# A change to a kernel

A Trainium2 kernel in raw Bass. Each change is traced through the code before it is run; then its result is given, and at the end why.

## The inputs

From the reference program:

~~~python
kernel_name = 'mk_perceiver_d2_seqx_r4_4dc64f'
~~~

The reference program's inputs, by name, type and shape:

~~~text
x: float32 [16, 64, 256]
ctx_1024: float32 [16, 1601, 256]
L0_xattn_Wq: float32 [256, 256]
L0_xattn_bq: float32 [256]
L0_xattn_Wk: float32 [256, 256]
L0_xattn_bk: float32 [256]
L0_xattn_Wv: float32 [256, 256]
L0_xattn_bv: float32 [256]
L0_attn_in_proj_w: float32 [1024, 256]
L0_attn_in_proj_b: float32 [1024]
L0_attn_conv_w: float32 [512, 1, 4]
L0_attn_conv_b: float32 [512]
L0_attn_x_proj_w: float32 [48, 512]
L0_attn_dt_proj_w: float32 [512, 16]
L0_attn_dt_proj_b: float32 [512]
L0_attn_A_log: float32 [512, 16]
L0_attn_D_param: float32 [512]
L0_attn_out_proj_w: float32 [256, 512]
L0_attn_out_proj_b: float32 [256]
L0_ffn_W_fc: float32 [1024, 256]
L0_ffn_W_proj: float32 [256, 1024]
L1_xattn_Wq: float32 [256, 256]
L1_xattn_bq: float32 [256]
L1_xattn_Wk: float32 [256, 256]
L1_xattn_bk: float32 [256]
L1_xattn_Wv: float32 [256, 256]
L1_xattn_bv: float32 [256]
L1_xattn_Wo: float32 [256, 256]
L1_xattn_bo: float32 [256]
L1_attn_Wq: float32 [256, 256]
L1_attn_bq: float32 [256]
L1_attn_Wk: float32 [256, 256]
L1_attn_bk: float32 [256]
L1_attn_Wv: float32 [256, 256]
L1_attn_bv: float32 [256]
L1_attn_Wo: float32 [256, 256]
L1_attn_bo: float32 [256]
L1_attn_Wtq: float32 [2, 256]
L1_attn_btq: float32 [2]
L1_attn_Wfq: float32 [256, 2]
L1_attn_bfq: float32 [256]
L1_ffn_gate_w: float32 [256, 8]
L1_ffn_gate_b: float32 [8]
L1_ffn_w1: float32 [8, 256, 256]
L1_ffn_b1: float32 [8, 256]
L1_ffn_w2: float32 [8, 256, 256]
L1_ffn_b2: float32 [8, 256]
~~~

## The kernel

This version passes the check below. Parts that the changes do not touch are left out, as marked.

~~~python
from contextlib import ExitStack
import numpy as np
import concourse.bass as bass
from concourse import mybir
F32 = mybir.dt.float32
F32R = mybir.dt.float32r
U32 = mybir.dt.uint32
ALU = mybir.AluOpType
ACT = mybir.ActivationFunctionType
AX = mybir.AxisListType
P = 128
B, L, D = 16, 64, 256
LK = 1601
TOK = B * L
TILES = TOK // P
KD = D // P
# ... lines 17 to 25 stand in the diff
FF = 1024
FM = FF // P
H, DH = 16, 16
HG = P // DH
DV = DH + 1
E, TOPK = 8, 2
# ... lines 32 to 38 left out
ROWV = {n: i for i, n in enumerate(("bv0", "outb", "bq4", "bk4", "bv4", "bo4", "bv5", "bo5", "bfq"))}
NROWS = len(ROWV)
class Names:
    pass
def tools(nc, ctx):
    def sb(name, shape, dt=F32):
        return ctx.enter_context(nc.sbuf_tensor(name, shape, dt))
    def ps(name, shape=(P, HALF), dt=F32):
        return ctx.enter_context(nc.psum_tensor(name, list(shape), dt))
    def sem(name):
        return ctx.enter_context(nc.semaphore(name))
    return sb, ps, sem
def col(k, name, i=0):
    a, _ = COLS[name]
# ... lines 53 to 55 left out
def layer_norm(nc, k, tag, loads=None, split=None):
    with ExitStack() as ctx:
        sb, ps, sem = tools(nc, ctx)
# ... lines 59 to 66 left out
        s_tp = sem(f"{tag}_tp_done")
        s_ev = sem(f"{tag}_ev")
        block = ctx.enter_context(nc.Block())
# ... lines 70 to 72 left out
        def _(e):
# ... lines 74 to 85 left out
            e.tensor_scalar(veps[:, :], mv[:, :, 1], EPS, None, ALU.add).then_inc(s_dve, 1)
            e.wait_ge(s_sd, 1)
            e.reciprocal(rstd[:, :], sd[:, :]).then_inc(s_dve, 1)
# ... lines 89 to 99 left out
        def _(e):
            e.wait_ge(s_dve, 3 if tag == "ln0" else 2)
            e.activation(sd[:, :], veps[:, :], ACT.Sqrt).then_inc(s_sd, 1)
            for t in range(TILES):
                e.wait_ge(s_tp, t + 1)
# ... lines 105 to 111 left out
        def _(e):
            if tag == "ln0":
                e.wait_ge(k.s_const, k.n_ident)
            for t in range(TILES):
# ... lines 116 to 118 left out
                for c in range(KD):
                    i = e.transpose(tp[t % 4][:, c * P:(c + 1) * P], k.xn[:, t, c * P:(c + 1) * P],
                                    k.ident[:, :])
                i.then_inc(s_tp, 1)
def tile_stats(e, k, t):
# ... lines 124 to 154 stand in the diff
        O = ps("O")
        X = ps("X")
        s_pp = sem("a_pp")
# ... lines 158 to 164 stand in the diff
        s_ex = sem("a_ex")
        s_tp = sem("a_tp")
        s_te = sem("a_te")
        s_pv = sem("a_pv")
        s_ri = sem("a_ri")
        s_on = sem("a_on")
        s_ot = sem("a_ot")
        s_oe = sem("a_oe")
        s_wv = sem("a_wv")
        s_xa = sem("a_xa")
# ... lines 175 to 206 stand in the diff
            def project(half):
                for n in range(4 * half, 4 * half + 4):
                    part, m, h = pblocks[n]
                    if n >= 2:
                        e.wait_ge(s_pe, n if n % 4 == 2 else n - 1)
                    w, src = ((k.wq0, k.xT), (k.wk0T, qT))[part]
                    for c in range(KD):
                        i = e.matmul(tps[n % 2][:, :], w[:, c, m * P:(m + 1) * P],
                                     src[:, c, h * HALF:(h + 1) * HALF], start=c == 0, stop=c == 1)
                    i.then_inc(s_pp, 1)
                if half:
                    e.wait_ge(s_q0, 1)
                for t in range(4 * half, 4 * half + 4):
                    for c in range(KD):
# ... lines 221 to 285 stand in the diff
                for n in range(4 * half, 4 * half + 4):
                    part, m, h = pblocks[n]
                    e.wait_ge(s_pp, n + 1)
                    if part == 0:
                        e.activation(qT[:, m, h * HALF:(h + 1) * HALF], tps[n % 2][:, :], ACT.Identity,
                                     bias=col(k, "bq0", m)).then_inc(s_pe, 1)
# ... lines 292 to 379 stand in the diff
        BH = HALF // L
        xpad = [sb(f"xpad{r}", [P, BH, L + KC - 1]) for r in range(2)]
        acc = [sb(f"acc{r}", [P, BH, L]) for r in range(2)]
        expA = sb("expA", [P, CH * DS])
        dtr = sb("dtr", [DTR, TOK])
        bc = sb("bc", [64, TOK])
# ... lines 386 to 404 left out
        block = ctx.enter_context(nc.Block())
        xblocks = [(c, h) for h in range(2) for c in range(CH)]
        @block.tensor
        def _(e):
            e.wait_ge(k.s_w2, k.n_w2)
            def project(n):
                if n >= 4:
                    e.wait_ge(s_xp, min(n - 3, 8))
                    if n - 3 > 8:
                        e.wait_ge(s_rs, n - 3 - 8)
                c, h = xblocks[n % 8]
                for kt in range(KD):
                    i = e.matmul(zp[n % 4][:, :], k.w_in[:, kt, (n // 8 * CH + c) * P:(n // 8 * CH + c + 1) * P],
                                 k.xT[:, kt, h * HALF:(h + 1) * HALF], start=kt == 0, stop=kt == 1)
                i.then_inc(s_in, 1)
            def x_proj(h):
                e.wait_ge(s_u, CH * (h + 1))
# ... lines 422 to 440 left out
        def _(e):
            def gate(n):
                c, h = xblocks[n]
                e.wait_ge(s_in, 8 + n + 1)
                e.activation(m.sres[:, c, h * HALF:(h + 1) * HALF], zp[n % 4][:, :], ACT.Silu,
                             bias=col(k, "inb", CH + c)).then_inc(s_rs, 1)
# ... lines 447 to 452 left out
            for n, (c, h) in enumerate(xblocks):
# ... lines 454 to 456 left out
                e.activation(xpad[n % 2][:, :, KC - 1:], zp[n % 4][:, :].rearrange("p (b l) -> p b l", l=L),
                             ACT.Identity, bias=col(k, "inb", c)).then_inc(s_xp, 1)
# ... lines 459 to 469 left out
            e.wait_ge(s_az, 2 * CH)
            e.activation(m.delta[:, :, :], m.delta[:, :, :], ACT.Exp, scale=-1.0).then_inc(s_ez, 1)
            a0, aw = COLS["alog"]
            e.activation(expA[:, :], k.cols[:, a0:a0 + aw], ACT.Exp).then_inc(s_a, 1)
            e.wait_ge(s_ez, 1)
            for h in range(2):
                e.activation(halves[h], halves[h], ACT.Ln, bias=1.0).then_inc(s_lz, 1)
# ... lines 477 to 481 left out
        def _(e):
# ... lines 483 to 485 left out
            def convolve(n):
# ... lines 487 to 490 left out
                for j in range(KC):
                    tap = col(k, "convw", c * KC + j)
                    if j == 0:
                        e.tensor_scalar(acc[r][:, :, :], xpad[r][:, :, 0:L], tap, col(k, "convb", c),
                                        ALU.mult, ALU.add).then_inc(s_cv, 1)
                    else:
                        e.wait_ge(s_cv, 4 * n + j)
                        e.scalar_tensor_tensor(acc[r][:, :, :], xpad[r][:, :, j:j + L], tap, acc[r][:, :, :],
                                               ALU.mult, ALU.add).then_inc(s_cv, 1)
# ... lines 500 to 504 left out
            def positive(h):
                for n in range(CH * h, CH * (h + 1)):
                    e.wait_ge(s_dt, n + 1)
                    e.wait_ge(s_az, n + 1)
                    e.tensor_scalar(m.du[:, n % CH, h * HALF:(h + 1) * HALF], dq[n % 2][:, :],
                                    col(k, "dtb", n % CH), 0.0, ALU.add, ALU.max).then_inc(s_rz, 1)
            def deltas(h):
                hs = slice(h * HALF, (h + 1) * HALF)
                e.wait_ge(s_rz, CH * (h + 1))
                e.wait_ge(s_lz, h + 1)
                for c in range(CH):
                    e.tensor_tensor(m.delta[:, c, hs], m.delta[:, c, hs], m.du[:, c, hs], ALU.add
                                    ).then_inc(s_dl, 1)
                if h == 1:
                    for c in range(1, CH):
                        e.wait_ge(s_dl, CH + c + 1)
# ... lines 521 to 524 left out
            for n in range(6, 8):
                convolve(n)
            positive(0)
            keep_rows(1)
# ... lines 529 to 535 stand in the diff
            deltas(1)
        @block.gpsimd
        def _(e):
            for n, (c, h) in enumerate(xblocks[:5]):
                hs = slice(h * HALF, (h + 1) * HALF)
                e.wait_ge(s_dl, n + 1)
                e.tensor_tensor(m.du[:, c, hs], m.delta[:, c, hs], m.u[:, c, hs], ALU.mult)
        @block.sync
        def _(e):
            e.wait_ge(s_xe, 2)
            e.dma_start(m.bc_dram, bc[32:64, :]).then_inc(s_bc, 16)
            e.wait_ge(s_bc, 16)
            load_state(e, m, 0, m.Bb[0], 0, m.s_bl[0])
            for q in range(2):
                load_state(e, m, q, m.Cb[q], DS, m.s_cl[q])
def load_state(e, m, n, buf, row, s):
    src = m.bc_dram[row + n:row + n + 1, :] if isinstance(n, int) else m.bc_dram[bass.ds(n + row, 1), :]
    e.dma_start(buf, src.to_broadcast([P, TOK])).then_inc(s, 16)
def mamba_scan(nc, k, m):
    with ExitStack() as ctx:
        sb, ps, sem = tools(nc, ctx)
# ... lines 557 to 569 left out
        s_xa = sem("n_xa")
        block = ctx.enter_context(nc.Block())
# ... lines 572 to 580 left out
        def _(e):
            load_state(e, m, 1, Bb[1], 0, s_bl[1])
            with e.Fori(1, DS // 2) as j:
                for q in range(2):
                    e.wait_ge(s_bu, j * (2 * CH) + (q - 1) * CH)
                    load_state(e, m, j * 2 + q, Bb[q], 0, s_bl[q])
                    e.wait_ge(s_hc, j * (2 * CH) + (q - 1) * CH)
                    load_state(e, m, j * 2 + q, Cb[q], DS, s_cl[q])
        @block.scalar
        def _(e):
            def body(n, q, c, s):
                by_batch = lambda a: a.rearrange("p (b l) -> p b l", l=L)[:, :, 1:L]
                e.wait_ge(s_h, s + 3)
                e.activation(by_batch(A[c % 2]), by_batch(m.delta[:, c, :]), ACT.Exp,
                             scale=m.negA[:, c, :][:, bass.ds(n, 1)]).then_inc(s_A, 1)
            steps(e, body)
        @block.gpsimd
        def _(e):
            def body(n, q, c, s):
                if c == 0:
                    e.wait_ge(s_bl[q], n * 8 + (16 - 8 * q))
                e.wait_ge(s_h, s + 1)
                e.tensor_tensor(dbu[c % ND][:, :], m.du[:, c, :], Bb[q], ALU.mult).then_inc(s_bu, 1)
            steps(e, body)
# ... lines 605 to 669 left out
        sb, ps, sem = tools(nc, ctx)
# ... lines 671 to 688 left out
        block = ctx.enter_context(nc.Block())
# ... lines 690 to 787 left out
def windowed_attention(nc, k):
    with ExitStack() as ctx:
        sb, _, _ = tools(nc, ctx)
        qT = sb("q4T", [P, TILES, KD, P])
# ... lines 792 to 794 left out
def windowed_projections(nc, k, qT, kT):
    with ExitStack() as ctx:
        sb, ps, sem = tools(nc, ctx)
# ... lines 798 to 802 left out
        TQ = [ps(f"TQ{i}") for i in range(2)]
# ... lines 804 to 810 left out
        with nc.Block() as block:
            @block.tensor
            def _(e):
                e.wait_ge(k.s_w4, k.n_w4)
                def turn(t):
                    e.wait_ge(s_rt, t + 1)
                    if t >= 2:
                        e.wait_ge(s_qe, t - 1)
                    for c in range(2 * KD):
                        i = e.transpose(TQ[t % 2][:, c * P:(c + 1) * P],
                                        rot[t % NR][:, c * HG:(c + 1) * HG, :].rearrange("p h d -> p (h d)"),
                                        k.ident[:, :])
                    i.then_inc(s_tq, 1)
                def project(t):
                    if t >= 4:
                        e.wait_ge(s_b, t - 3)
                    for c in range(KD):
                        i = e.matmul(Q[t % 4][:, 0:D], k.xT[:, c, t * P:(t + 1) * P], k.w4[0][:, c, :],
                                     start=c == 0, stop=c == 1)
                    i.then_inc(s_pj, 1)
# ... lines 831 to 837 left out
            def _(e):
                for t in range(TILES):
                    e.wait_ge(s_tq, t + 1)
                    src = TQ[t % 2][:, :].rearrange("p (c n) -> p c n", n=P)
                    e.activation(qT[:, t, :, :], src[:, 0:KD, :], ACT.Copy)
                    e.activation(kT[:, t, :, :], src[:, KD:2 * KD, :], ACT.Copy).then_inc(s_qe, 1)
            @block.gpsimd
            def _(e):
                e.wait_ge(k.s_w4, k.n_w4)
                for t in range(TILES):
                    e.wait_ge(s_b, t + 1)
                    if t >= NR:
                        e.wait_ge(s_rt, t - NR + 1)
                    hd = DH // 2
                    sn = [k.trig[:, 1, i * hd:(i + 1) * hd].unsqueeze(1).to_broadcast([P, 2 * H, hd]) for i in range(2)]
                    e.tensor_tensor(t2[t % NR][:, :, 0:hd], k.qkb[:, t, :, hd:DH], sn[0], ALU.mult)
                    e.tensor_tensor(t2[t % NR][:, :, hd:DH], k.qkb[:, t, :, 0:hd], sn[1], ALU.mult).then_inc(s_sn, 1)
            @block.vector
            def _(e):
                e.wait_ge(k.s_w4, k.n_w4)
                bias = rowvec(k, "bq4").rearrange("p (h d) -> p h d", d=DH)
                def queries(t):
                    e.wait_ge(s_pj, t + 1)
                    e.tensor_tensor(k.qkb[:, t, 0:H, :], Q[t % 4][:, 0:D].rearrange("p (h d) -> p h d", d=DH), bias,
                                    ALU.add).then_inc(s_b, 1)
# ... lines 863 to 887 left out
    scale = float(DH) ** -0.5
    with ExitStack() as ctx:
        sb, ps, sem = tools(nc, ctx)
        qs = [sb(f"hqs{i}", [P, KD, P]) for i in range(2)]
        kb = [sb(f"hkb{i}", [P, 2, KD, HG * L]) for i in range(2)]
        mx = [sb(f"hmx{i}", [P, H]) for i in range(2)]
        sm = [sb(f"hsm{i}", [P, H, L]) for i in range(2)]
        pb = [sb(f"hpb{i}", [P, H, L]) for i in range(2)]
        pT = sb("hpT", [P, H // 2, P])
        v2 = [sb(f"hv2{i}", [P, H // 2, 2, 2, DV]) for i in range(2)]
        ri = sb("hri", [P, H])
        on = [sb(f"hon{i}", [P, D]) for i in range(2)]
        onT = sb("honT", [P, KD, P])
        S = ps("hS", [P, 2 * HALF])
        TP = [ps(f"hTP{i}") for i in range(2)]
        O = ps("hO")
        X = ps("hX")
        s_z = sem("h_z")
        s_v2 = sem("h_v2")
        s_qs = sem("h_qs")
        s_sc = sem("h_sc")
        s_mk = sem("h_mk")
        s_mx = sem("h_mx")
        s_sm = sem("h_sm")
        s_ex = sem("h_ex")
        s_tp = sem("h_tp")
        s_te = sem("h_te")
        s_pv = sem("h_pv")
        s_ri = sem("h_ri")
        s_on = sem("h_on")
        s_ot = sem("h_ot")
        s_oe = sem("h_oe")
        s_wo = sem("h_wo")
        s_xa = sem("h_xa")
        block = ctx.enter_context(nc.Block())
        def pipeline(e, sub):
            for i in range(4):
                sub(i, i % 2, i - 2, i - 3, lambda t: t >= 0)
            with e.Fori(2, TILES // 2) as j:
                for r in range(2):
                    sub(j * 2 + r, r, j * 2 + (r - 2), j * 2 + (r - 3), lambda t: True)
            for i in range(TILES, TILES + 3):
                sub(i, i % 2, i - 2, i - 3, lambda t: t < TILES)
# ... lines 931 to 1050 left out
def phase_attention(nc, k):
    scale = 1.0 / float(D) ** 0.5
    n_pairs = float(L * L)
    with ExitStack() as ctx:
        sb, ps, sem = tools(nc, ctx)
        qT = sb("q5T", [P, KD, TOK])
# ... lines 1057 to 1065 left out
        rowsum, mean, rowsq, var, std, thr, mx, tot = (small[:, i, :] for i in range(8))
# ... lines 1067 to 1071 left out
        pT = sb("p5T", [P, TILES, P])
# ... lines 1073 to 1078 left out
        bias = sb("bias5", [P, D])
        BK = [ps(f"BK{i}") for i in range(8)]
        s_pe = sem("p_pe")
# ... lines 1082 to 1084 left out
        block = ctx.enter_context(nc.Block())
# ... lines 1086 to 1116 left out
            def project(n):
                w, m, h = n // 4, n // 2 % 2, n % 2
                if n >= 4:
                    ac(("qk", n - 4))
                for c in range(KD):
                    i = e.matmul(BK[n % 4][:, :], k.w5[w][:, c, m * P:(m + 1) * P],
                                 k.xT[:, c, h * HALF:(h + 1) * HALF], start=c == 0, stop=c == 1)
                done(i, ("qk", n))
# ... lines 1125 to 1191 left out
        def _(e):
# ... lines 1193 to 1223 left out
            for g in range(4):
                pe(("cT", g))
                src = BK[4 + g][:, :].rearrange("p (u c n) -> p c u n", u=2, c=KD)
                dst = cnT[:, :, 2 * g * P:(2 * g + 2) * P].rearrange("p c (u n) -> p c u n", u=2)
                done(e.activation(dst, src, ACT.Copy), ("cT", g))
        @block.gpsimd
        def _(e):
            e.memset(pb[:, :, :], 0.0).then_inc(s_z, 1)
            e.memset(k.one[:, :], 1.0).then_inc(s_z, 1)
            e.wait_ge(s_z, 2)
            for x in range(2):
                split_expert(e, k, x, x, 0)
        @block.sync
        def _(e):
            for x in range(2):
                load_expert(e, k, x, x)
        @block.vector
        def _(e):
# ... lines 1242 to 1293 left out
            chain(e.tensor_scalar(ok[:, :, :], ok[:, :, :], -NEG, NEG, ALU.mult, ALU.add), "add")
# ... lines 1295 to 1298 left out
            done(e.tensor_tensor(sm[:, :, :], sm[:, :, :], wide(mx), ALU.subtract), "sub")
            ac("exp")
            for b in range(2):
                rows = slice(64 * b, 64 * b + 64)
# ... lines 1303 to 1306 left out
            done(e.tensor_copy(pT[:, 0:4, :], BK[4][:, :].rearrange("p (t n) -> p t n", n=P)), ("pT", 0))
# ... lines 1308 to 1324 left out
def load_expert(e, k, x, r):
    for i in range(2):
        src = k.w_experts[i][x] if isinstance(x, int) else k.w_experts[i][bass.ds(x, 1)].squeeze(0)
# ... lines 1328 to 1337 left out
def experts(nc, k, out):
    with ExitStack() as ctx:
        sb, ps, sem = tools(nc, ctx)
# ... lines 1341 to 1363 left out
        block = ctx.enter_context(nc.Block())
# ... lines 1365 to 1374 left out
        def _(e):
            with e.Fori(1, E // 2) as j:
                for r in range(2):
                    e.wait_ge(k.s_ws, j * 4 + (2 * r - 2))
                    load_expert(e, k, j * 2 + r, r)
            tiles = out.rearrange("b l d -> (b l) d").rearrange("(t p) d -> p t d", p=P)
            for g in range(4):
                e.wait_ge(s_a, 4 * E + g + 1)
                e.dma_start(tiles[:, 2 * g:2 * g + 2, :], k.x[:, 2 * g:2 * g + 2, :]).then_inc(s_out, 16)
            e.wait_ge(s_out, 64)
# ... lines 1385 to 1457 left out
        def _(e):
            a0, _ = COLS["b1"]
            def body(x, r, j):
                e.wait_ge(s_r, x * 4 + 1)
                src = slice(x * 2 + a0, x * 2 + a0 + 2) if isinstance(x, int) else bass.ds(x * 2 + a0, 2)
                e.tensor_copy(b1[r][:, :], k.cols[:, src]).then_inc(s_b1, 1)
                if not isinstance(x, int):
                    e.wait_ge(s_o, j * 8 + (4 * r - 3))
                    split_expert(e, k, x, r, j)
            per_expert(e, body)
        @block.vector
        def _(e):
# ... lines 1470 to 1499 left out
            def shares():
                for g in range(4):
                    e.wait_ge(s_g, 3 + g)
                    x = k.x[:, 2 * g:2 * g + 2, :].rearrange("p t d -> p (t d)")
                    e.tensor_tensor(x, x, OB[g][:, :], ALU.add).then_inc(s_a, 1)
# ... lines 1505 to 1522 left out
def perceiver(nc, t, out):
    with ExitStack() as ctx:
        sb, ps, sem = tools(nc, ctx)
        k = Names()
        k.ctx, k.ctxT = t["ctx"], t["ctxT"]
        k.x = sb("x", [P, TILES, D])
        k.xn = sb("xn", [P, TILES, D])
        k.xT = sb("xT", [P, KD, TOK])
        k.ident = sb("ident", [P, P])
        k.cols = sb("cols", [P, NCOLS])
        k.rows = sb("rows", [P, NROWS, D])
        k.bc_dram = nc.dram_tensor("bc_rows", (2 * DS, TOK), F32, kind="Internal").ap()
        k.trig = sb("trig", [P, 2, DH])
# ... lines 1536 to 1540 left out
        k.iota8 = sb("iota8", [P, E])
        k.stats = sb("stats", [P, TILES, 6])
        k.wtq = sb("wtq", [P, KD, 2])
        k.wfq = sb("wfq", [2, D])
        k.btq = sb("btq", [P, 2])
        k.wg = sb("wg", [P, KD, E])
        k.gateb = sb("gateb", [P, E])
        k.b2 = sb("b2", [E, D])
        k.s_w5, k.s_w6 = sem("s_w5"), sem("s_w6")
        k.n_w5 = 16 * 7
        k.n_w6 = 16 * 3
        k.s_w3, k.s_w4 = sem("s_w3"), sem("s_w4")
        k.n_w3 = 32
# ... lines 1554 to 1596 stand in the diff
                e.tensor_scalar(k.masked[:, :], k.causal[:, :], -NEG, NEG, ALU.mult, ALU.add)
            @block.gpsimd
            def _(e):
                n = 0
                def chain(ins):
                    nonlocal n
                    n += 1
                    ins.then_inc(k.s_const, 1)
                    e.wait_ge(k.s_const, n)
# ... lines 1606 to 1611 stand in the diff
                for b in range(2):
                    keep(k.causal[64 * b:64 * b + 64, :], ALU.is_ge, 0.0, 0, [[-1, L]], 1)
                chain(e.memset(k.own_head[:, :], 1.0))
# ... lines 1615 to 1618 left out
                    keep(k.diag64[64 * b:64 * b + 64, :], ALU.not_equal, 1.0, 0, [[-1, L]], 1)
                chain(e.memset(k.same_batch[:, :], 0.0))
                for b in range(2):
# ... lines 1622 to 1655 stand in the diff
                    e.dma_start(k.w4[i][:, :, :], t[f"w4{i}"].rearrange("(c p) n -> p c n", p=P)).then_inc(k.s_w4, 16)
                for i in range(4):
                    e.dma_start(k.w5[i][:, :, :], t[f"w5{i}"].rearrange("(c p) n -> p c n", p=P)).then_inc(k.s_w5, 16)
                for c in range(KD):
                    e.dma_start(k.c0T[:, c, :].rearrange("p (b n) -> p b n", n=L),
                                t["ctxT"][:, c * P:(c + 1) * P, 0:L].rearrange("b p n -> p b n")).then_inc(k.s_w4, 16)
        layer_norm(nc, k, "ln1", late_weights)
        with ExitStack() as mctx:
            sb, _, _ = tools(nc, mctx)
            m = Names()
            m.bc_dram = k.bc_dram
            m.u, m.sres, m.delta, m.du = (sb(n, [P, CH, TOK]) for n in ("u", "sres", "delta", "du"))
            m.diagD = sb("diagD", [P, CH, P])
            m.negA = sb("negA", [P, CH, DS])
            m.Bb = [sb("Bb0", [P, TOK])[:, :], k.w_in[:, 0, :]]
            m.Cb = [sb(f"Cb{i}", [P, TOK])[:, :] for i in range(2)]
            m.s_bl = [sem(f"n_bl{i}") for i in range(2)]
# ... lines 1673 to 1679 stand in the diff
            k.qkb = sb("qkb", [P, TILES, 2 * H, DH])
            k.vx = sb("vx", [P, TILES, H, DV])
            k.vs = sb("vs", [P, TILES, H, DV])
# ... lines 1683 to 1685 left out
                def _(e):
                    for b in range(2):
                        e.dma_start(k.vs[64 * b:64 * b + 64, :, :, :], k.vx[64 * (1 - b):64 * (1 - b) + 64, :, :, :]
                                    ).then_inc(k.s_vs, 16)
            spiking_ffn(nc, k)
            layer_norm(nc, k, "ln3", swap_batches)
            windowed_attention(nc, k)
        ctx3.close()
        layer_norm(nc, k, "ln4")
# ... lines 1695 to 1701 left out
            k.one = sb("one", [P, 1])
# ... lines 1703 to 1708 left out
def rotary():
    half = DH // 2
# ... lines 1711 to 1715 left out
def layout(inputs):
# ... lines 1717 to 1726 left out
    rows = [a[n] for n in ("L0_xattn_bv", "L0_attn_out_proj_b", "L1_xattn_bq", "L1_xattn_bk", "L1_xattn_bv",
# ... lines 1728 to 1754 left out
~~~

## The check

Each version is built for the chip and then run in the instruction-level simulator with its race detector on. The run must end, and the outputs must be finite and agree with the reference within bounds. A version can fail by a data race, a semaphore race, a deadlock, NaN or inf, wrong values, a read of memory that it has not written, or a refusal by the build. The simulator fills memory that was never written with NaN and refuses most reads of bytes that still belong to an earlier tile. The race detector takes semaphore waits and drains, with what follows from them, as order. Queue order serves between TensorE's matmuls and transposes, except in the row-tile case below; on another engine it does not order a compute instruction's write after an earlier compute instruction's read, whatever the distance. It also counts as data races, when nothing orders them, two engines on one PSUM bank and 32-partition quadrant, reads included; two matmuls from different row tiles of one tiling mode into one bank and quadrant; and two Pool instructions in which different Q7 cores both read or both write the same 16 partitions, the cores being counted from each operand's start partition. A wait on an engine's compute instruction covers its earlier compute instructions. Most reads of SBUF or PSUM bytes last written under another tensor's name are refused, padding included.

## Change 1, to the kernel above

~~~diff
--- before.py
+++ after.py
@@ -17,9 +17,9 @@
 HALF = 512
 EPS = 1e-5
 NEG = -3.0e38
-ROWS = 13
-FULL = LK // ROWS
-LAST = LK - FULL * ROWS
+ROWS = LK // P
+MAIN = ROWS * P
+REST = LK - MAIN
 SC_W = [min(HALF, LK - c * HALF) for c in range(4)]
 DI, DS, DTR, KC = 512, 16, 16, 4
 CH = DI // P
@@ -124,31 +124,30 @@
     pick = (lambda a: a[:, t, :]) if isinstance(t, int) else (lambda a: a[:, bass.ds(t, 1), :].squeeze(1))
     return e.bn_stats(pick(k.stats), pick(k.x))
 def load_columns(e, k, i, r):
-    src = k.ctxT[2 * i:2 * i + 2] if isinstance(i, int) else k.ctxT[bass.ds(i * 2, 2), :, :]
-    e.dma_start(k.cT[r][:, :, :, :], src.rearrange("b (c p) n -> p b c n", p=P)).then_inc(k.s_dT[r], 16)
+    e.dma_start(k.cT[r][:, :, :, :], k.ctxT[2 * i:2 * i + 2].rearrange("b (c p) n -> p b c n", p=P)
+                ).then_inc(k.s_dT[r], 16)
 def load_rows(e, k, i, r):
-    src = k.ctx[2 * i:2 * i + 2] if isinstance(i, int) else k.ctx[bass.ds(i * 2, 2), :, :]
-    e.dma_start(k.cN[r][0:FULL, :, :, :],
-                src[:, 0:FULL * ROWS, :].rearrange("b (p c) d -> p b c d", c=ROWS)).then_inc(k.s_dN[r], 16)
-    e.dma_start(k.cN[r][FULL:FULL + 1, :, 0:LAST, :],
-                src[:, FULL * ROWS:LK, :].rearrange("b (p c) d -> p b c d", p=1)).then_inc(k.s_dN[r], 16)
-def cross_attention(nc, k):
+    e.dma_start(k.cN[r][:, :, :, :], k.ctx[2 * i:2 * i + 2, 0:MAIN, :].rearrange("b (p c) d -> p b c d", c=ROWS)
+                ).then_inc(k.s_dN[r], 16)
+def load_rest(e, k):
+    e.dma_start(k.cR[0:64, :, :], k.ctx[:, MAIN:MAIN + 64, :].rearrange("b p d -> p b d")).then_inc(k.s_dR, 16)
+    e.dma_start(k.cR[64:REST, :, :], k.ctx[:, MAIN + 64:LK, :].rearrange("b p d -> p b d")).then_inc(k.s_dR, 16)
+def cross_attention(nc, k, loads):
     scale = 1.0 / float(D) ** 0.5
     with ExitStack() as ctx:
         sb, ps, sem = tools(nc, ctx)
-        qT = sb("qT", [P, KD, TOK])
-        qkT = sb("qkT", [P, KD, TOK + P])
+        qT = k.xn[:, :, :].rearrange("p t d -> p (t d)").rearrange("p (c n) -> p c n", c=KD)
+        qkT = sb("qkT", [P, KD, TOK])
         qbk = sb("qbk", [P, TILES])
-        qs = [sb(f"qs{r}", [P, KD, P]) for r in range(2)]
-        cT, cN, s_dT, s_dN = k.cT, k.cN, k.s_dT, k.s_dN
+        cT, cN, cR, s_dT, s_dN = k.cT, k.cN, k.cR, k.s_dT, k.s_dN
         prob = [sb(f"prob{r}", [P, LK]) for r in range(2)]
-        pT = sb("pT", [P, ROWS, P])
+        pT = sb("pT", [P, ROWS + 1, P])
         mx = sb("mx", [P, 1])
         full_max = sb("full_max", [P, 1])
         nbias = sb("nbias", [P, 1])
         total = [sb(f"total{r}", [P, 1]) for r in range(2)]
         rinv = sb("rinv", [P, 1])
-        on = [sb(f"on{r}", [P, D]) for r in range(2)]
+        on = sb("on", [P, D])
         onT = sb("onT", [P, KD, P])
         S = ps("S", [P, 4 * HALF])
         tps = [ps(f"ptp{i}") for i in range(2)]
@@ -158,7 +157,6 @@
         s_pe = sem("a_pe")
         s_qb = sem("a_qb")
         s_q0 = sem("a_q0")
-        s_qs = sem("a_qs")
         s_sc = sem("a_sc")
         s_m1 = sem("a_m1")
         s_mx = sem("a_mx")
@@ -175,32 +173,21 @@
         block = ctx.enter_context(nc.Block())
         groups = [range(0, 4), range(4, 8), range(8, 12), range(12, 13)]
         pblocks = [(part, m, h) for h in range(2) for part in range(2) for m in range(KD)]
-        def pipeline(e, sub, second_half):
-            for i in range(2):
-                sub(i, i % 2, lambda d, i=i: i - d >= 0)
-                if i == 0:
-                    second_half()
-            with e.Fori(1, TILES // 2) as j:
-                sub(j * 2, 0, lambda d: True)
-                sub(j * 2 + 1, 1, lambda d: True)
-            for i in range(TILES, TILES + 2):
-                sub(i, i % 2, lambda d, i=i: i - d < TILES)
+        def keys(c):
+            return slice(c, c + (P - 1) * ROWS + 1, ROWS) if c < ROWS else slice(MAIN, LK)
+        def n_keys(c):
+            return P if c < ROWS else REST
         @block.sync
         def _(e):
-            e.wait_ge(s_sc, 1)
-            load_columns(e, k, 2, 0)
-            e.wait_ge(s_sc, 2)
-            load_columns(e, k, 3, 1)
-            e.wait_ge(s_pv, 1)
-            load_rows(e, k, 2, 0)
-            with e.Fori(2, TILES // 2) as j:
-                for r in range(2):
-                    e.wait_ge(s_sc, j * 2 + (r - 1))
-                    load_columns(e, k, j * 2 + r, r)
-                    e.wait_ge(s_pv, j * 2 + (r - 2))
-                    load_rows(e, k, j * 2 + (r - 1), 1 - r)
-            e.wait_ge(s_pv, TILES - 2)
-            load_rows(e, k, TILES - 1, 1)
+            load_rest(e, k)
+            load_columns(e, k, 1, 1)
+            load_rows(e, k, 1, 1)
+            loads(e)
+            for i in range(2, TILES):
+                e.wait_ge(s_sc, i - 1)
+                load_columns(e, k, i, i % 2)
+                e.wait_ge(s_pv, i - 1)
+                load_rows(e, k, i, i % 2)
         @block.tensor
         def _(e):
             e.wait_ge(k.s_w0, k.n_w0)
@@ -221,65 +208,73 @@
                         i = e.matmul(X[:, t:t + 1], qT[:, c, t * P:(t + 1) * P], col(k, "bk0", c),
                                      start=c == 0, stop=c == 1)
                 i.then_inc(s_qb, 1)
-            def second_half():
-                project(1)
-                e.wait_ge(s_q0, 2)
-                e.wait_ge(s_pe, 8)
+            def turn(i, g):
+                if 4 * i + g >= 2:
+                    e.wait_ge(s_te, 4 * i + g - 1)
+                for c in groups[g]:
+                    j = e.transpose(tps[g % 2][0:n_keys(c), (c % 4) * P:(c % 4 + 1) * P], prob[i % 2][:, keys(c)],
+                                    k.ident[:, :])
+                j.then_inc(s_tp, 1)
+            def scores(i):
+                r = i % 2
+                e.wait_ge(s_dT[r], 16 * (i // 2 + 1))
+                e.wait_ge(s_ex, i)
+                for c, w in enumerate(SC_W):
+                    for kt in range(KD):
+                        for b in range(2):
+                            q = i * P + 64 * b
+                            j = e.matmul(S[64 * b:64 * b + 64, c * HALF:c * HALF + w], qkT[:, kt, q:q + 64],
+                                         cT[r][:, b, kt, c * HALF:c * HALF + w], start=kt == 0, stop=kt == 1)
+                j.then_inc(s_sc, 1)
+            def values(i, g):
+                r = i % 2
+                e.wait_ge(s_te, 4 * i + g + 1)
+                if g == 0:
+                    e.wait_ge(s_on, i)
+                for c in groups[g]:
+                    for b in range(2):
+                        v = cN[r][:, b, c, :] if c < ROWS else cR[:, 2 * i + b, :]
+                        j = e.matmul(O[64 * b:64 * b + 64, 0:D], pT[0:n_keys(c), c, 64 * b:64 * b + 64], v,
+                                     start=c == 0, stop=c == ROWS)
+                return j
+            def weighted(i):
+                e.wait_ge(s_on, i + 1)
+                if i:
+                    e.wait_ge(s_xa, i)
+                for c in range(KD):
+                    j = e.transpose(X[:, c * P:(c + 1) * P], on[:, c * P:(c + 1) * P], k.ident[:, :])
+                j.then_inc(s_ot, 1)
+            def project_out(i):
+                e.wait_ge(s_oe, i + 1)
+                for c in range(KD):
+                    j = e.matmul(X[:, D:2 * D], onT[:, c, :], k.wv0[:, c, :], start=c == 0, stop=c == 1)
+                j.then_inc(s_wv, 1)
             project(0)
-            def turn(i, q, g):
-                if g >= 2:
-                    e.wait_ge(s_te, (i - 1) * 4 + g - 1)
-                for c in groups[g]:
-                    kc = FULL + (c < LAST)
-                    j = e.transpose(tps[g % 2][0:kc, (c % 4) * P:(c % 4 + 1) * P],
-                                    prob[q][:, c:c + (kc - 1) * ROWS + 1:ROWS], k.ident[:, :])
-                j.then_inc(s_tp, 1)
-            def sub(i, r, live):
-                if live(1):
+            e.wait_ge(s_pe, 4)
+            scores(0)
+            project(1)
+            e.wait_ge(s_q0, 2)
+            e.wait_ge(s_pe, 8)
+            for i in range(1, TILES + 2):
+                if i <= TILES:
                     e.wait_ge(s_ex, i)
                     for g in range(2):
-                        turn(i, 1 - r, g)
-                if live(2):
-                    e.wait_ge(s_on, i - 1)
-                    for c in range(KD):
-                        j = e.transpose(X[:, c * P:(c + 1) * P], on[r][:, c * P:(c + 1) * P], k.ident[:, :])
-                    j.then_inc(s_ot, 1)
-                if live(0):
-                    e.wait_ge(s_qs, i + 1)
-                    e.wait_ge(s_dT[r], 16 * (i // 2 + 1) if isinstance(i, int) else (i - r) * 8 + 16)
-                    e.wait_ge(s_ex, i)
-                    for c, w in enumerate(SC_W):
-                        for kt in range(KD):
-                            for b in range(2):
-                                j = e.matmul(S[64 * b:64 * b + 64, c * HALF:c * HALF + w],
-                                             qs[r][:, kt, 64 * b:64 * b + 64],
-                                             cT[r][:, b, kt, c * HALF:c * HALF + w],
-                                             start=kt == 0, stop=kt == 1)
-                    j.then_inc(s_sc, 1)
-                if live(2):
-                    e.wait_ge(s_oe, i - 1)
-                    for c in range(KD):
-                        j = e.matmul(X[:, D:2 * D], onT[:, c, :], k.wv0[:, c, :], start=c == 0, stop=c == 1)
-                    j.then_inc(s_wv, 1)
-                if live(1):
-                    q = 1 - r
-                    e.wait_ge(s_dN[q], 32 * ((i - 1) // 2 + 1) if isinstance(i, int) else (i - 1 - q) * 16 + 32)
-                    def pv(g):
-                        e.wait_ge(s_te, (i - 1) * 4 + g + 1)
-                        if g == 0:
-                            e.wait_ge(s_on, i - 1)
-                        for c in groups[g]:
-                            kc = FULL + (c < LAST)
-                            for b in range(2):
-                                j = e.matmul(O[64 * b:64 * b + 64, 0:D], pT[0:kc, c, 64 * b:64 * b + 64],
-                                             cN[q][0:kc, b, c, :], start=c == 0, stop=c == ROWS - 1)
-                        return j
+                        turn(i - 1, g)
+                if i >= 2:
+                    weighted(i - 2)
+                if i < TILES:
+                    scores(i)
+                if i >= 2:
+                    project_out(i - 2)
+                if i <= TILES:
+                    e.wait_ge(s_dN[(i - 1) % 2], 16 * ((i - 1) // 2 + 1))
+                    if i == 1:
+                        e.wait_ge(k.s_dR, 32)
                     for g in range(2):
-                        pv(g)
-                        turn(i, q, g + 2)
-                    pv(2)
-                    pv(3).then_inc(s_pv, 1)
-            pipeline(e, sub, second_half)
+                        values(i - 1, g)
+                        turn(i - 1, g + 2)
+                    values(i - 1, 2)
+                    values(i - 1, 3).then_inc(s_pv, 1)
         @block.scalar
         def _(e):
             def move(half):
@@ -292,88 +287,77 @@
                     else:
                         e.activation(qkT[:, m, h * HALF:(h + 1) * HALF], tps[n % 2][:, :], ACT.Copy
                                      ).then_inc(s_pe, 1)
-            second_half = lambda: move(1)
+            def softmax(i):
+                if i >= 2:
+                    e.wait_ge(s_tp, (i - 1) * 4)
+                e.wait_ge(s_mx, i + 1)
+                e.activation(prob[i % 2][:, :], S[:, 0:LK], ACT.Exp, bias=nbias[:, :], scale=scale,
+                             accum_out=total[i % 2][:, :]).then_inc(s_ex, 1)
             move(0)
-            def sub(i, r, live):
-                if live(2):
+            softmax(0)
+            move(1)
+            for i in range(1, TILES + 2):
+                if i >= 2:
                     e.wait_ge(s_ot, i - 1)
-                    if not isinstance(i, int) or i > 2:
+                    if i > 2:
                         e.wait_ge(s_wv, i - 2)
                     e.activation(onT[:, :, :], X[:, 0:D].rearrange("p (c n) -> p c n", c=KD), ACT.Copy
                                  ).then_inc(s_oe, 1)
-                if live(0):
-                    if not isinstance(i, int) or i >= 2:
-                        e.wait_ge(s_tp, (i - 1) * 4)
-                    e.wait_ge(s_mx, i + 1)
-                    e.activation(prob[r][:, :], S[:, 0:LK], ACT.Exp, bias=nbias[:, :], scale=scale,
-                                 accum_out=total[r][:, :]).then_inc(s_ex, 1)
-            pipeline(e, sub, second_half)
+                if i < TILES:
+                    softmax(i)
         @block.vector
         def _(e):
-            e.wait_ge(k.s_rows, 16)
+            e.wait_ge(k.s_bv, 16)
             e.tensor_tensor(k.x[:, :, :], k.x[:, :, :],
                             rowvec(k, "bv0").unsqueeze(1).to_broadcast([P, TILES, D]), ALU.add)
-            e.memset(qkT[:, :, TOK:TOK + P], 0.0)
             def scale_qbk(half):
                 at = slice(4 * half, 4 * half + 4)
                 e.wait_ge(s_qb, half + 1)
                 e.tensor_scalar(qbk[:, at], X[:, at], scale, None, ALU.mult).then_inc(s_q0, 1)
-                e.wait_ge(s_pe, 4 * (half + 1))
-                e.wait_ge(s_q0, half + 1)
-            second_half = lambda: scale_qbk(1)
+            def evacuate(i, g):
+                e.wait_ge(s_tp, 4 * i + g + 1)
+                if g == 0:
+                    e.wait_ge(s_pv, i)
+                n, c0 = len(groups[g]), groups[g][0]
+                rows = n_keys(c0)
+                e.tensor_copy(pT[0:rows, c0:c0 + n, :],
+                              tps[g % 2][0:rows, 0:n * P].rearrange("p (c n) -> p c n", n=P)).then_inc(s_te, 1)
+            def maximum(i):
+                e.wait_ge(s_sc, i + 1)
+                e.reduce_max(mx[:, :], S[:, 0:LK], AX.X).then_inc(s_m1, 1)
+                e.wait_ge(s_m1, i * 2 + 1)
+                e.wait_ge(s_q0, 1 + i // 4)
+                e.tensor_scalar(full_max[:, :], mx[:, :], scale, qbk[:, i:i + 1], ALU.mult, ALU.add
+                                ).then_inc(s_m1, 1)
+                e.wait_ge(s_m1, i * 2 + 2)
+                e.wait_ge(s_ex, i)
+                e.tensor_scalar(nbias[:, :], full_max[:, :], -1.0, qbk[:, i:i + 1], ALU.mult, ALU.add
+                                ).then_inc(s_mx, 1)
             scale_qbk(0)
-            def queries(i, r):
-                src = qkT[:, :, i * P:(i + 1) * P] if isinstance(i, int) else qkT[:, :, bass.ds(i * P, P)]
-                e.tensor_copy(qs[r][:, :, :], src).then_inc(s_qs, 1)
-            queries(0, 0)
-            def evacuate(i, g):
-                e.wait_ge(s_tp, (i - 1) * 4 + g + 1)
-                if g == 0:
-                    e.wait_ge(s_pv, i - 1)
-                n, c0 = len(groups[g]), groups[g][0]
-                if c0 < LAST:
-                    e.tensor_copy(pT[0:FULL + 1, 0:LAST, :],
-                                  tps[0][0:FULL + 1, 0:LAST * P].rearrange("p (c n) -> p c n", n=P))
-                    e.tensor_copy(pT[0:FULL, LAST:4, :],
-                                  tps[0][0:FULL, LAST * P:4 * P].rearrange("p (c n) -> p c n", n=P)
-                                  ).then_inc(s_te, 1)
-                else:
-                    e.tensor_copy(pT[0:FULL, c0:c0 + n, :],
-                                  tps[g % 2][0:FULL, 0:n * P].rearrange("p (c n) -> p c n", n=P)
-                                  ).then_inc(s_te, 1)
-            def sub(i, r, live):
-                if live(1):
+            maximum(0)
+            scale_qbk(1)
+            for i in range(1, TILES + 2):
+                if i <= TILES:
                     for g in range(2):
-                        evacuate(i, g)
-                one = (lambda a, n: a[:, n:n + 1] if isinstance(n, int) else a[:, bass.ds(n, 1)])
-                if live(0):
-                    e.wait_ge(s_sc, i + 1)
-                    e.reduce_max(mx[:, :], S[:, 0:LK], AX.X).then_inc(s_m1, 1)
-                    e.wait_ge(s_m1, i * 2 + 1)
-                    e.tensor_scalar(full_max[:, :], mx[:, :], scale, one(qbk, i), ALU.mult, ALU.add
-                                    ).then_inc(s_m1, 1)
-                    e.wait_ge(s_m1, i * 2 + 2)
-                    e.wait_ge(s_ex, i)
-                    e.tensor_scalar(nbias[:, :], full_max[:, :], -1.0, one(qbk, i), ALU.mult, ALU.add
-                                    ).then_inc(s_mx, 1)
-                    queries(i + 1, 1 - r)
-                if live(2):
+                        evacuate(i - 1, g)
+                if i < TILES:
+                    maximum(i)
+                if i >= 2:
                     e.wait_ge(s_wv, i - 1)
-                    dst = k.x[:, i - 2, :] if isinstance(i, int) else k.x[:, bass.ds(i - 2, 1), :].squeeze(1)
-                    e.tensor_tensor(dst, dst, X[:, D:2 * D], ALU.add).then_inc(s_xa, 1)
-                if live(1):
-                    q = 1 - r
+                    e.tensor_tensor(k.x[:, i - 2, :], k.x[:, i - 2, :], X[:, D:2 * D], ALU.add).then_inc(s_xa, 1)
+                if i <= TILES:
                     for g in (2, 3):
-                        evacuate(i, g)
-                if live(2):
+                        evacuate(i - 1, g)
+                if i >= 2:
                     e.wait_ge(s_xa, i - 1)
                     tile_stats(e, k, i - 2)
-                if live(1):
-                    e.reciprocal(rinv[:, :], total[q][:, :]).then_inc(s_ri, 1)
+                if i <= TILES:
+                    e.reciprocal(rinv[:, :], total[(i - 1) % 2][:, :]).then_inc(s_ri, 1)
                     e.wait_ge(s_ri, i)
                     e.wait_ge(s_pv, i)
-                    e.tensor_scalar(on[q][:, :], O[:, 0:D], rinv[:, :], None, ALU.mult).then_inc(s_on, 1)
-            pipeline(e, sub, second_half)
+                    if i >= 2:
+                        e.wait_ge(s_ot, i - 1)
+                    e.tensor_scalar(on[:, :], O[:, 0:D], rinv[:, :], None, ALU.mult).then_inc(s_on, 1)
 def mamba_front(nc, k, m):
     with ExitStack() as ctx:
         sb, ps, sem = tools(nc, ctx)
@@ -529,7 +513,7 @@
             for c in range(CH):
                 e.tensor_scalar(m.diagD[:, c, :], k.ident[:, :], col(k, "dpar", c), None, ALU.mult)
             positive(1)
-            e.wait_ge(k.s_rows, 32)
+            e.wait_ge(k.s_rows, 16)
             e.tensor_tensor(k.x[:, :, :], k.x[:, :, :],
                             rowvec(k, "outb").unsqueeze(1).to_broadcast([P, TILES, D]), ALU.add)
             deltas(0)
@@ -1554,43 +1538,56 @@
         k.n_w4 = 16 * (5 + KD)
         k.s_w2 = sem("s_w2")
         k.n_w2 = 80 + 1
+        k.s_bv = sem("s_bv")
         k.s_x, k.s_rows, k.s_const, k.s_w0 = (sem(n) for n in ("s_x", "s_rows", "s_const", "s_w0"))
         k.n_ident = k.n_const = 8 + 3 + 3 + E
         k.n_w0 = 64
+        k.w_in = sb("w_in", [P, KD, 2 * DI])
+        k.w_xp = sb("w_xp", [P, CH, 64])
+        k.w_dt = sb("w_dt", [DTR, DI])
+        k.w_out = sb("w_out", [P, CH, D])
         ctx1 = ctx.enter_context(ExitStack())
         sb1, _, _ = tools(nc, ctx1)
         k.wq0, k.wk0T, k.wv0 = (sb1(n, [P, KD, D]) for n in ("wq0", "wk0T", "wv0"))
         k.cT = [sb1(f"cT{r}", [P, 2, KD, LK]) for r in range(2)]
-        k.cN = [sb1(f"cN{r}", [FULL + 1, 2, ROWS, D]) for r in range(2)]
+        k.cN = [sb1(f"cN{r}", [P, 2, ROWS, D]) for r in range(2)]
+        k.cR = sb1("cR", [REST, B, D])
+        k.s_dR = sem("a_dR")
         k.s_dT = [sem(f"a_dT{r}") for r in range(2)]
         k.s_dN = [sem(f"a_dN{r}") for r in range(2)]
-        def load_vectors(e, a, b):
+        def load_vectors(e, a, b, s):
             e.dma_start(k.rows[:, a:b, :].rearrange("p r d -> p (r d)"),
                         t["rows"][a:b].rearrange("r d -> (r d)").unsqueeze(0).to_broadcast([P, (b - a) * D])
-                        ).then_inc(k.s_rows, 16)
-        def early_loads(block):
-            @block.sync
-            def _(e):
-                load_columns(e, k, 1, 1)
-                load_rows(e, k, 1, 1)
-                e.dma_start(k.trig[:, :, :], t["trig"]).then_inc(k.s_w4, 16)
-                e.dma_start(k.wtq[:, :, :], t["wtq"].rearrange("(c p) n -> p c n", p=P)).then_inc(k.s_w5, 16)
-                e.dma_start(k.wfq[:, :], t["wfq"]).then_inc(k.s_w5, 16)
-                e.dma_start(k.btq[:, :], t["btq"].unsqueeze(0).to_broadcast([P, 2])).then_inc(k.s_w5, 16)
-                e.dma_start(k.wg[:, :, :], t["wg"].rearrange("(c p) n -> p c n", p=P)).then_inc(k.s_w6, 16)
-                e.dma_start(k.gateb[:, :], t["gateb"].unsqueeze(0).to_broadcast([P, E])).then_inc(k.s_w6, 16)
-                e.dma_start(k.b2[:, :], t["b2"]).then_inc(k.s_w6, 16)
+                        ).then_inc(s, 16)
+        def early_loads(e):
+            e.dma_start(k.w_in[:, :, :], t["w_in"].rearrange("(c p) n -> p c n", p=P)).then_inc(k.s_w2, 16)
+            e.dma_start(k.w_xp[:, :, 0:DTR], t["w_xp"][:, 0:DTR].rearrange("(c p) n -> p c n", p=P)
+                        ).then_inc(k.s_w2, 16)
+            e.dma_start(k.w_xp[:, :, 32:64], t["w_xp"][:, DTR:DTR + 2 * DS].rearrange("(c p) n -> p c n", p=P)
+                        ).then_inc(k.s_w2, 16)
+            e.dma_start(k.w_dt[:, :], t["w_dt"]).then_inc(k.s_w2, 16)
+            e.dma_start(k.w_out[:, :, :], t["w_out"].rearrange("(c p) n -> p c n", p=P)).then_inc(k.s_w2, 16)
+            load_vectors(e, 1, NROWS, k.s_rows)
+            e.dma_start(k.trig[:, :, :], t["trig"]).then_inc(k.s_w4, 16)
+            e.dma_start(k.wtq[:, :, :], t["wtq"].rearrange("(c p) n -> p c n", p=P)).then_inc(k.s_w5, 16)
+            e.dma_start(k.wfq[:, :], t["wfq"]).then_inc(k.s_w5, 16)
+            e.dma_start(k.btq[:, :], t["btq"].unsqueeze(0).to_broadcast([P, 2])).then_inc(k.s_w5, 16)
+            e.dma_start(k.wg[:, :, :], t["wg"].rearrange("(c p) n -> p c n", p=P)).then_inc(k.s_w6, 16)
+            e.dma_start(k.gateb[:, :], t["gateb"].unsqueeze(0).to_broadcast([P, E])).then_inc(k.s_w6, 16)
+            e.dma_start(k.b2[:, :], t["b2"]).then_inc(k.s_w6, 16)
         with nc.Block() as block:
             @block.sync
             def _(e):
                 e.dma_start(k.x[:, :, :], t["x"].rearrange("b l d -> (b l) d").rearrange("(t p) d -> p t d", p=P)
                             ).then_inc(k.s_x, 16)
+                load_columns(e, k, 0, 0)
+                load_rows(e, k, 0, 0)
+            @block.scalar
+            def _(e):
                 e.dma_start(k.cols[:, :], t["cols"]).then_inc(k.s_w0, 16)
                 for n, w in (("wq0", k.wq0), ("wk0T", k.wk0T), ("wv0", k.wv0)):
                     e.dma_start(w[:, :, :], t[n].rearrange("(c p) n -> p c n", p=P)).then_inc(k.s_w0, 16)
-                load_vectors(e, 0, 1)
-                load_columns(e, k, 0, 0)
-                load_rows(e, k, 0, 0)
+                load_vectors(e, 0, 1, k.s_bv)
             @block.vector
             def _(e):
                 e.wait_ge(k.s_const, k.n_const)
@@ -1606,6 +1603,7 @@
                 def keep(m, op, fill, base, pattern, mult):
                     chain(e.affine_select(out=m, in_=m, compare_op=op, fill=fill, base=base,
                                           pattern=pattern, channel_multiplier=mult))
+                e.memset(k.w_xp[:, :, DTR:32], 0.0).then_inc(k.s_w2, 1)
                 chain(e.memset(k.ident[:, :], 0.0))
                 keep(k.ident[:, :], ALU.not_equal, 1.0, 0, [[-1, P]], 1)
                 chain(e.memset(k.causal[:, :], 1.0))
@@ -1622,34 +1620,19 @@
                     chain(e.memset(k.same_batch[64 * b:64 * b + 64, 64 * b:64 * b + 64], 1.0))
                 for i in range(E):
                     chain(e.memset(k.iota8[:, i:i + 1], float(i)))
-        layer_norm(nc, k, "ln0", early_loads)
-        cross_attention(nc, k)
+        layer_norm(nc, k, "ln0")
+        cross_attention(nc, k, early_loads)
         ctx1.close()
-        ctx4, ctx3, ctx2 = (ctx.enter_context(ExitStack()) for _ in range(3))
-        sb4, sb3, sb2 = (tools(nc, c)[0] for c in (ctx4, ctx3, ctx2))
+        ctx4, ctx3 = (ctx.enter_context(ExitStack()) for _ in range(2))
+        sb4, sb3 = (tools(nc, c)[0] for c in (ctx4, ctx3))
         k.w5 = [sb4(f"w5{i}", [P, KD, D]) for i in range(4)]
         k.w4 = [sb4(f"w4{i}", [P, KD, D]) for i in range(4)]
         k.c0T = sb4("c0T", [P, KD, TOK])
         k.w_fc = sb3("w_fc", [P, KD, FF])
         k.w_pr = sb3("w_pr", [P, FM, D])
-        k.w_in = sb2("w_in", [P, KD, 2 * DI])
-        k.w_xp = sb2("w_xp", [P, CH, 64])
-        k.w_dt = sb2("w_dt", [DTR, DI])
-        k.w_out = sb2("w_out", [P, CH, D])
         def late_weights(block):
-            @block.gpsimd
-            def _(e):
-                e.memset(k.w_xp[:, :, DTR:32], 0.0).then_inc(k.s_w2, 1)
             @block.sync
             def _(e):
-                e.dma_start(k.w_in[:, :, :], t["w_in"].rearrange("(c p) n -> p c n", p=P)).then_inc(k.s_w2, 16)
-                e.dma_start(k.w_xp[:, :, 0:DTR], t["w_xp"][:, 0:DTR].rearrange("(c p) n -> p c n", p=P)
-                            ).then_inc(k.s_w2, 16)
-                e.dma_start(k.w_xp[:, :, 32:64], t["w_xp"][:, DTR:DTR + 2 * DS].rearrange("(c p) n -> p c n", p=P)
-                            ).then_inc(k.s_w2, 16)
-                e.dma_start(k.w_dt[:, :], t["w_dt"]).then_inc(k.s_w2, 16)
-                e.dma_start(k.w_out[:, :, :], t["w_out"].rearrange("(c p) n -> p c n", p=P)).then_inc(k.s_w2, 16)
-                load_vectors(e, 1, NROWS)
                 e.dma_start(k.w_fc[:, :, :], t["w_fc"].rearrange("(c p) n -> p c n", p=P)).then_inc(k.s_w3, 16)
                 e.dma_start(k.w_pr[:, :, :], t["w_pr"].rearrange("(c p) n -> p c n", p=P)).then_inc(k.s_w3, 16)
                 for i in range(4):
@@ -1673,7 +1656,6 @@
             m.s_cl = [sem(f"n_cl{i}") for i in range(2)]
             mamba_front(nc, k, m)
             mamba_scan(nc, k, m)
-        ctx2.close()
         layer_norm(nc, k, "ln2")
         with ExitStack() as wctx:
             sb, _, _ = tools(nc, wctx)
~~~

### Trace

1. The hunks in order:
   - Constants: ROWS = 1601 // 128 = 12, MAIN = 1536, REST = 65.
   - `load_columns` and `load_rows` take static indices, one row DMA instead of two; `load_rest` is new, on `s_dR`.
   - `cross_attention`: `qT` becomes a view of `k.xn`, `qs` goes, `on` becomes single, `pT` has 13 slots.
   - All engine programs are unrolled; `Fori` and `s_qs` go.
   - `mamba_front` waits on `s_rows` for 16.
   - `w_in`, `w_xp`, `w_dt` and `w_out` become long-lived and load inside cross attention; `bv0` gets `s_bv`; some first loads move to the scalar queue; the `w_xp` memset moves to the first Pool block.

2. Key split. `keys(c)` for c = 11 runs 11 to 11+127·12 = 1535; c = 12 is 1536..1600, 65 columns. `load_rows` puts key p·12+c at partition p, slot c, the same map. `cR` partition p holds key 1536+p; its DMAs cover 0:64 and 64:65, so all 65 partitions are written. Group 3 transposes into `tps[1][0:65, 0:128]`, is copied to `pT[0:65, 12, :]`, and meets `cR[:, 2*i+b, :]`, [65, 256]. K is 65 on both operands. `stop=c == ROWS` is c = 12, the last. Shapes agree.

3. Loads. `s_dN[r]` rises 16 per tile and the wait is `16 * ((i - 1) // 2 + 1)`: tile 0 16, tile 2 32, tile 7 64. `s_dT` likewise. Refill i = 2 waits `s_sc` 1 and `s_pv` 1, both for tile 0 in slot 0; i = 7 waits 6 and 6, covering tile 5. Does the serial queue block? `scores(5)` needs the sync queue past `s_pv` 3, posted in PE trip 3. The queue stays ahead of its users. `s_dR` gets two DMAs and the wait is their full total, 32.

4. Prologue. `project(0)` ends with `s_pe` heading to 4 and `s_qb` 1. PE waits `s_pe` 4, then `scores(0)` reads qkT columns 0..127, in the first half. Scalar: move(0), softmax(0), move(1). PE's n = 4 needs `s_pe` 3, n = 5 needs 4, and n = 6 needs 6, which follows softmax(0). That needs `s_mx` 1 from `maximum(0)`, needing `s_sc` 1 and `s_q0` 1, both available by then. No cycle. The X columns 4..7 are written after `s_q0` 1, so VectorE's X read is over. Before the loop PE waits `s_q0` 2 and `s_pe` 8, freeing X and both tps banks.

5. Could the `qT` view collide with layer norm's `xn`? Writes to it follow `s_pp`, in a block after `ln0`'s block. The last PE read of `xn` in `ln0` precedes the `xT` writes its consumers depend on. The tensor's name stays `xn`, and all of qT is written (`s_pe` 2 and 6) before part 1 reads. `ln1` rewrites `xn` later.

6. Loop semaphores for tps and pT. `turn(0,2)` waits `s_te` 1 and `turn(1,0)` waits 3, which is the copy of group 2 out of tps[0]. `turn(1,1)` waits 4. `evacuate(i,0)` waits `s_pv` i, so pT of the previous tile has been consumed. `values(i,0)` waits `s_on` i before overwriting O. `softmax(2)` waits `s_tp` 4, all four turns of tile 0 on prob[0].

7. Single `on`: is it overwritten while PE transposes it? Trip i writes tile i-1 after `s_ot` i-1, which is `weighted(i-2)`. That wait is explicit for i >= 2. `rinv` is rewritten in trip i after `s_wv` i-1; `project_out(i-2)` follows `weighted`, which waited `s_on` i-1, so the old read is done. `total` slots: `softmax(i+1)` waits `s_mx` i+2, issued after trip i's reciprocal on VectorE, and a wait on a compute instruction covers that engine's earlier compute instructions.

8. Small VectorE buffers. `mx`: the prior read posts `s_m1` 2i, which was waited. `full_max`: the prior read posts `s_mx` i, then `s_ex` i, then scores(i), then `s_sc` i+1, which is waited first. `nbias` waits `s_ex` i. `qbk`: the removed `s_q0` wait reappears in `maximum` as `1 + i // 4`, 1 for tiles 0..3 and 2 for 4..7. That also orders the initial `k.x` bias add before the per-tile adds. The removed `s_pe` wait served only the dropped query copy.

9. X bank. `weighted(i)` waits `s_xa` i, so VectorE has read the previous product; ScalarE reads after `s_ot`; `project_out` waits `s_oe`; VectorE reads after `s_wv`. ScalarE rewrites `onT` after `s_wv` i-2. The Trainium skill treats two engines on one bank and quadrant as a collision, and these waits alternate them. S: the max ends before `s_mx`, Exp follows, and the next scores wait `s_ex`.

10. Middle and last trips. In trip 4 PE does turns of tile 3, `weighted(2)` (`s_on` 3, `s_xa` 2, both from Vector trip 3), scores(4) and `project_out(2)` (`s_oe` 3, which ScalarE posts before softmax(4)). Trip 8 finishes tile 7's values; trip 9 does `weighted(7)` with `s_on` 8 and `s_xa` 7, and `project_out(7)`. Vector's last wait, `s_wv` 8, is met. Every count is posted earlier.

11. Moved loads. `s_w2`: five DMAs plus one memset equals 81; memset columns 16:32 are disjoint from DMA columns 0:16 and 32:64. `s_rows` now has one DMA and the printed wait is 16; `s_bv` is 16. Other `s_rows` waits, if any, are in left-out lines. `s_w5` is 3+4 = 7 DMAs, `s_w4` 1+4+2 = 7, `s_w6` 3. `s_w0` is still four DMAs; PE waits for it and ScalarE's use of `cols` follows `s_pp`.

12. Space in cross attention, bytes per partition: cT 51232, cN 49152, cR 16384, the three small weights 6144, long-lived weights 15360, x/xn/xT 24576, rows 9216, ident 512, qkT 8192, prob 12808, pT 6656, on and onT 2048, scalars about 60. That is 202340. Printed small tensors add about 2.5 KB; `cols` and a few masks are partly unseen, perhaps 2 KB. The Trainium skill gives about 208 KiB, 212992, usable. It fits with several KB spare, though the total is not exact. The phases after Mamba carry 15360 more, and their totals cannot be formed.

13. No printed access lacks an order or a writer. The riskiest is the single `on`, closed by `e.wait_ge(s_ot, i - 1)`. What remains is space and unseen waits. A pass is the forecast.

Verdict before the run: it passes the check (chance of passing: 82 in 100).

### Result

The version passed the check. It also gave the right result on a Trainium2 chip.

## Why change 1 passed

A near version failed with a semaphore race:

~~~text
SemaphoreRace: DVE (I-986) waits for semaphore $106 s_rows >= 16, which can be met by Activation (I-61) (incremented it to 16) and also by SP (I-245) (incremented it to 32): on hardware the wait may pass after either.
~~~

From that version to this one:

~~~diff
--- before.py
+++ after.py
@@ -308,5 +308,5 @@
         @block.vector
         def _(e):
-            e.wait_ge(k.s_rows, 16)
+            e.wait_ge(k.s_bv, 16)
             e.tensor_tensor(k.x[:, :, :], k.x[:, :, :],
                             rowvec(k, "bv0").unsqueeze(1).to_broadcast([P, TILES, D]), ALU.add)
@@ -514,5 +514,5 @@
                 e.tensor_scalar(m.diagD[:, c, :], k.ident[:, :], col(k, "dpar", c), None, ALU.mult)
             positive(1)
-            e.wait_ge(k.s_rows, 32)
+            e.wait_ge(k.s_rows, 16)
             e.tensor_tensor(k.x[:, :, :], k.x[:, :, :],
                             rowvec(k, "outb").unsqueeze(1).to_broadcast([P, TILES, D]), ALU.add)
@@ -1539,4 +1539,5 @@
         k.s_w2 = sem("s_w2")
         k.n_w2 = 80 + 1
+        k.s_bv = sem("s_bv")
         k.s_x, k.s_rows, k.s_const, k.s_w0 = (sem(n) for n in ("s_x", "s_rows", "s_const", "s_w0"))
         k.n_ident = k.n_const = 8 + 3 + 3 + E
@@ -1555,8 +1556,8 @@
         k.s_dT = [sem(f"a_dT{r}") for r in range(2)]
         k.s_dN = [sem(f"a_dN{r}") for r in range(2)]
-        def load_vectors(e, a, b):
+        def load_vectors(e, a, b, s):
             e.dma_start(k.rows[:, a:b, :].rearrange("p r d -> p (r d)"),
                         t["rows"][a:b].rearrange("r d -> (r d)").unsqueeze(0).to_broadcast([P, (b - a) * D])
-                        ).then_inc(k.s_rows, 16)
+                        ).then_inc(s, 16)
         def early_loads(e):
             e.dma_start(k.w_in[:, :, :], t["w_in"].rearrange("(c p) n -> p c n", p=P)).then_inc(k.s_w2, 16)
@@ -1567,5 +1568,5 @@
             e.dma_start(k.w_dt[:, :], t["w_dt"]).then_inc(k.s_w2, 16)
             e.dma_start(k.w_out[:, :, :], t["w_out"].rearrange("(c p) n -> p c n", p=P)).then_inc(k.s_w2, 16)
-            load_vectors(e, 1, NROWS)
+            load_vectors(e, 1, NROWS, k.s_rows)
             e.dma_start(k.trig[:, :, :], t["trig"]).then_inc(k.s_w4, 16)
             e.dma_start(k.wtq[:, :, :], t["wtq"].rearrange("(c p) n -> p c n", p=P)).then_inc(k.s_w5, 16)
@@ -1587,5 +1588,5 @@
                 for n, w in (("wq0", k.wq0), ("wk0T", k.wk0T), ("wv0", k.wv0)):
                     e.dma_start(w[:, :, :], t[n].rearrange("(c p) n -> p c n", p=P)).then_inc(k.s_w0, 16)
-                load_vectors(e, 0, 1)
+                load_vectors(e, 0, 1, k.s_bv)
             @block.vector
             def _(e):
~~~

The place that could most easily have broken is the load of the bias rows. Change 1 moves the `bv0` load to the scalar queue, `load_vectors(e, 0, 1, k.s_bv)`, while the other rows load from the sync queue inside cross attention, `load_vectors(e, 1, NROWS, k.s_rows)`. Two DMAs from two queues then have no fixed completion order.

In the near version both raised `s_rows`, and VectorE waited for 16. The message names the result: the wait "can be met by Activation (I-61) (incremented it to 16) and also by SP (I-245) (incremented it to 32)". The other load's increments, or a mix of both, could release the add that reads `rowvec(k, "bv0")` before row 0 has landed.

The rule is in the message, and the Trainium skill's DMA page says the same of two DMAs in flight that share one semaphore. Here `s_bv` has one DMA and the wait `e.wait_ge(k.s_bv, 16)` is its full count; `s_rows` has one DMA, and `mamba_front` waits for 16. Each wait has one source.

The single `on` buffer holds through `e.wait_ge(s_ot, i - 1)`, and the `qkT` score operands through `e.wait_ge(s_pe, 4)` and `e.wait_ge(s_pe, 8)`.

The trace in hindsight. The forecast was right. Step 11 touches the deciding place: "`s_rows` now has one DMA and the printed wait is 16; `s_bv` is 16". It counts correctly but does not say why one shared semaphore would race.

Step 10 is false in "Vector's last wait, `s_wv` 8, is met": in the last trip, i = 9, `e.wait_ge(s_xa, i - 1)` for 8 comes after it, before `tile_stats`. The add just before that wait posts the count, so the step's conclusion stands.

Step 11 leaves other `s_rows` waits to left-out lines, and step 12 guesses at unseen tensors; the pass settles the space doubt and the check found no race there.

To carry over. When a change moves one of two DMAs that share a semaphore to another queue, check that each increment a wait does not count is ordered after that wait or after the increments it counts: here, one semaphore per load with the full 16 leaves no such increment.
